# A change to a kernel

A Trainium2 kernel in Tile for eight cores. Each change is traced through the code before it is run; then its result is given, and at the end why.

## The inputs

From the reference program:

~~~python
kernel_name = 'mk_adaln_d1_jaxref_r8_9634cd'
~~~

The reference program's inputs, by name, type and shape, before any split over the cores:

~~~text
L0_attn_hidden_states: bfloat16 [4, 256, 256]
L0_attn_Wq: bfloat16 [256, 2048]
L0_attn_Wk: bfloat16 [256, 2048]
L0_attn_Wv: bfloat16 [256, 2048]
L0_attn_Wo: bfloat16 [2048, 256]
L0_ffn_w_gate: bfloat16 [1024, 256]
L0_ffn_w_up: bfloat16 [1024, 256]
L0_ffn_w_down: bfloat16 [256, 1024]
L0_c: bfloat16 [4, 256]
L0_wmod: bfloat16 [256, 1536]
~~~

## The kernel

This version passes the check below.

~~~python
import concourse.bass as bass
from concourse import mybir
from concourse.libnrt import (
    TRN2_NUM_CORES_PER_NODE,
    PhysicalAddress,
    get_dma_mask_from_physical,
    logical_to_physical_core_id,
)
BF = mybir.dt.bfloat16
F32 = mybir.dt.float32
U32 = mybir.dt.uint32
ALU = mybir.AluOpType
ACTF = mybir.ActivationFunctionType
AX = mybir.AxisListType
NEG = -1.0e30
ROOT_SCALE = 128.0 ** -0.25
EPS = 1e-5
ARMS = 4 * TRN2_NUM_CORES_PER_NODE
def input_shard_spec():
    pair = ("core_a", "core_b")
    return {
        "L0_attn_hidden_states": (pair, None, None),
        "L0_c": (pair, None),
        "L0_attn_Wq": (None, "hbm"),
        "L0_attn_Wk": (None, "hbm"),
        "L0_attn_Wv": (None, "hbm"),
        "L0_attn_Wo": ("hbm", None),
        "L0_ffn_w_gate": (pair + ("hbm",), None),
        "L0_ffn_w_up": (pair + ("hbm",), None),
        "L0_ffn_w_down": (None, pair + ("hbm",)),
    }
WARM, KEEP = 6, 4
ORDER = """Bp3 Bp2 Be3A Bp1 Be2A Vp0 Be1A Sp01 Ve0D Sp11 Bp5 X101 Bp4 Be5A X111 Bp7 X001 Be4A X011 Bp0 E111 Be7D Mp E101
Be0D Sp02 E001 Vp2 Mr Ms X102 E011 Sp00 R01 Vp3 X002 Ve2A N101G Mg Sp10 E002 R11 N001G Ve3D Gp E102 Bp6 N011G
X110 Ge Tp01 R02 X100 Vp1 N102G Be6A N002D X000 Fp N111G E100 Te01 Sp03 E000 Fe H2 Tp02 Xo X103 Ve1A Tp11 Fs H7
R00 X003 E103 Op01 Te11 N000G Sp13 E003 Te02 Op11 X113 N100G Oe01A E110 R03 Op02 N003D N103G X010 Tp00 E113 Wp01
X013 H3 Oe11A Tp03 Te00 Oe02A Sp12 H6 Te03 E010 Op00 X012 Op03 E013 H0 Oe00D Wp11 R10 Wp02 Oe03A X112 N010G Wp00
E012 R13 N110D Wp03 N013D E112 N113G Tp10 Pa R12 Ps Te10 H1 Tp13 N012D Op10 N112D H5 Te13 Tp12 Oe10A Op13 H4
Te12 Wp10 Oe13A Op12 Wp13 Oe12A Rw rp Rp Wp12 D"""
def kernel(tc, ins, outs):
    nc = tc.nc
    x, c = ins["L0_attn_hidden_states"], ins["L0_c"]
    wq, wk, wv, wo = (ins["L0_attn_W" + k] for k in "qkvo")
    wg, wu, wd, wmod = ins["L0_ffn_w_gate"], ins["L0_ffn_w_up"], ins["L0_ffn_w_down"], ins["L0_wmod"]
    out = outs[0]
    PE, ACT, DVE, POOL = (mybir.EngineType.PE, mybir.EngineType.Activation, mybir.EngineType.DVE,
                          mybir.EngineType.Pool)
    with (
        tc.sbuf_pool(name="sb", bufs=1) as sb,
        tc.sbuf_pool(name="wk", bufs=8) as wkp,
        tc.psum_pool(name="ps3", bufs=3) as ps3,
        tc.psum_pool(name="ps", bufs=2) as ps,
        tc.psum_pool(name="ps1", bufs=1) as ps1,
    ):
        def psum(tag, shape, dt=F32):
            pool = {"acc": ps1, "proj": ps3}.get(tag, ps)
            return pool.tile(shape, dt, tag=tag, name=tag)
        xt = sb.tile([128, 2, 256], BF, name="xt")
        nc.sync.dma_start(out=xt[:], in_=x[:, :, :].rearrange("b (t p) d -> p (b t) d", p=128))
        cT = sb.tile([128, 2, 1], BF, name="cT")
        with nc.allow_non_contiguous_dma(reason="tiny"):
            nc.scalar.dma_start(out=cT[:], in_=c[:, :].rearrange("b (k p) -> p k b", p=128))
        nc.scalar.preload_act_table_set("natural_log_exp_and_others")
        wm = sb.tile([128, 2, 1536], BF, name="wm")
        wmv = wmod[:, :].rearrange("(k p) f -> p k f", p=128)
        wqs = sb.tile([128, 2, 1024], BF, name="wqs")
        wks = sb.tile([128, 2, 1024], BF, name="wks")
        wvs = sb.tile([128, 2, 1024], BF, name="wvs")
        wos = sb.tile([128, 8, 256], BF, name="wos")
        wgn = sb.tile([128, 256], BF, name="wgn")
        wun = sb.tile([128, 256], BF, name="wun")
        wdn = sb.tile([128, 2, 128], BF, name="wdn")
        def load_w(dst, src, hh):
            s = slice(512 * hh, 512 * hh + 512)
            nc.sync.dma_start(out=dst[:, :, s], in_=src[:, s].rearrange("(k p) f -> p k f", p=128))
        nc.sync.dma_start(out=wm[:, :, 0:512], in_=wmv[:, :, 0:512])
        load_w(wks, wk, 0)
        load_w(wqs, wq, 0)
        load_w(wvs, wv, 0)
        load_w(wks, wk, 1)
        load_w(wqs, wq, 1)
        nc.sync.dma_start(out=wm[:, :, 512:1536], in_=wmv[:, :, 512:1536])
        load_w(wvs, wv, 1)
        nc.sync.dma_start(out=wos[:], in_=wo[:, :].rearrange("(h p) f -> p h f", p=128))
        nc.sync.dma_start(out=wgn[:], in_=wg[:, :])
        nc.sync.dma_start(out=wun[:], in_=wu[:, :])
        nc.sync.dma_start(out=wdn[:], in_=wd[:, :].rearrange("(k p) f -> p k f", p=128))
        zer = sb.tile([128, 512], BF, name="zer")
        one = sb.tile([128, 2], BF, name="one")
        epst = sb.tile([128, 1], F32, name="epst")
        ident = sb.tile([128, 128], BF, name="ident")
        every = sb.tile([128, 8, 256], BF, name="every")
        part = sb.tile([128, 256], BF, name="part")
        recv = sb.tile([128, 8, 256], BF, name="recv")
        fin = sb.tile([128, 256], BF, name="fin")
        wmine = sb.tile([128, 768], BF, name="wmine")
        wall = sb.tile([128, 8, 768], BF, name="wall")
        st = sb.tile([128, 2, 6], F32, name="st")
        mv = sb.tile([128, 2, 2], F32, name="mv")
        rs = sb.tile([128, 2], F32, name="rs")
        xh = sb.tile([128, 2, 256], BF, name="xh")
        with tc.manual_schedule(engines={POOL}):
            nc.gpsimd.memset(ident[:].bitcast(U32), 0)
            nc.gpsimd.affine_select(out=ident[:], in_=ident[:], pattern=[[-1, 128]], compare_op=ALU.not_equal,
                                    fill=1.0, base=0, channel_multiplier=1)
            pid_p = nc.gpsimd.partition_id()
            half_p = nc.gpsimd.snap(pid_p % 2)
            nc.gpsimd.memset(every[:].rearrange("p r d -> p (r d)").bitcast(U32), 0)
        def ln_rstd(out, var, nm):
            lv = sb.tile([128, var.shape[1]], F32, name=nm)
            nc.scalar.activation(lv[:], var, ACTF.Ln, bias=epst[:])
            nc.scalar.activation(out, lv[:], ACTF.Exp, scale=-0.5)
        es = sb.tile([128, 2], F32, name="es")
        sl = sb.tile([128, 2], F32, name="sl")
        shl = sb.tile([128, 2, 2], BF, name="shl")
        def mod_matmuls(j0, n, plus_one=()):
            mp = psum("pt", [128, n, 2])
            for j in range(n):
                for k in range(2):
                    nc.tensor.matmul(mp[:, j, :], wm[:, k, 128 * (j0 + j):128 * (j0 + j) + 128], shl[:, k, :],
                                     start=(k == 0), stop=(k == 1 and j not in plus_one))
                if j in plus_one:
                    nc.tensor.matmul(mp[:, j, :], ident[:], one[:], start=False, stop=True)
            return mp
        def modulate(dst, tps, m):
            nc.vector.tensor_scalar(dst[:, 0, :], tps[0][:], m[:, 2:3], m[:, 0:1], ALU.mult, ALU.add)
            nc.scalar.activation(dst[:, 1, :], tps[1][:], ACTF.Identity, bias=m[:, 1:2], scale=m[:, 3:4])
        with tc.collective(replica_groups=[list(range(8))], shared_outs=[wall[:], recv[:], every[:]], sems=3) as cc:
            hT = sb.tile([128, 2, 256], BF, name="hT")
            m1 = sb.tile([128, 4], F32, name="m1")
            warm = psum("s", [128, 512])
            with tc.manual_schedule(engines={PE, DVE}):
                nc.vector.memset(zer[:].bitcast(U32), 0)
                nc.vector.memset(epst[:], EPS)
                nc.vector.memset(one[:, 0:1], 1.0)
                nc.vector.memset(one[:, 1:2], 0.0)
                pid = nc.vector.partition_id()
                half = nc.vector.snap(pid % 2)
                half_t = nc.tensor.snap(nc.tensor.partition_id() % 2)
                own_t = nc.tensor.snap(half_t * 128)
                oth_t = nc.tensor.snap(128 - half_t * 128)
                peer = nc.vector.snap(nc.s_assert_within(
                    pid + 1 - half * 2, 0, 7,
                    skip_runtime_bounds_check_because="p^1 of a core index below 8 is below 8") * 256)
                for _ in range(WARM):
                    nc.tensor.matmul(warm[:], zer[:, 0:128], zer[:], start=True, stop=True)
                for t in range(2):
                    nc.vector.bn_stats(st[:, t, :], xt[:, t, :])
                nc.scalar.activation(es[:], cT[:, :, 0], ACTF.Exp, scale=-1.0)
                nc.vector.tensor_scalar(es[:], es[:], 1.0, None, ALU.add)
                nc.vector.bn_aggr(mv[:, 0, :], st[:, 0, :])
                nc.vector.reciprocal(es[:], es[:])
                nc.vector.bn_aggr(mv[:, 1, :], st[:, 1, :])
                ln_rstd(rs[:], mv[:, :, 1], "lv1")
                nc.vector.tensor_mul(sl[:], es[:], cT[:, :, 0])
                nc.vector.tensor_scalar(xh[:, 0, :], xt[:, 0, :], mv[:, 0, 0:1], None, ALU.subtract)
                nc.vector.tensor_copy(shl[:, :, 0], sl[:])
                nc.vector.tensor_scalar(xh[:, 1, :], xt[:, 1, :], mv[:, 1, 0:1], None, ALU.subtract)
                nc.vector.tensor_sub(shl[:, :, 1], sl[:], shl[:, :, 0])
                mp = mod_matmuls(0, 4, plus_one=(2, 3))
                dg = sb.tile([128, 2, 128], BF, name="dg")
                for t in range(2):
                    nc.vector.tensor_scalar(dg[:, t, :], ident[:], rs[:, t:t + 1], None, ALU.mult)
                tps = []
                for k in range(2):
                    tp = psum("proj", [128, 256])
                    for t, at in ((0, oth_t), (1, own_t)):
                        nc.tensor.matmul(tp[:, bass.ds(at, 128)], xh[:, t, 128 * k:128 * k + 128], dg[:, t, :],
                                         start=True, stop=True)
                    tps.append(tp)
                nc.vector.tensor_reduce(m1[:], mp[:], AX.X, ALU.add)
                modulate(hT, tps, m1)
            mask = sb.tile([128, 2, 256], BF, name="mask")
            maskq = sb.tile([128, 2, 256], BF, name="maskq")
            nc.gpsimd.memset(mask[:].rearrange("p a b -> p (a b)").bitcast(U32), 0)
            for t in range(2):
                m = mask[:, t, :]
                nc.gpsimd.affine_select(out=m, in_=m, pattern=[[-1, 256]], compare_op=ALU.is_ge, fill=NEG,
                                        base=31 + 128 * t, channel_multiplier=1)
                nc.gpsimd.affine_select(out=m, in_=m, pattern=[[1, 256]], compare_op=ALU.is_ge, fill=NEG,
                                        base=31 - 128 * t, channel_multiplier=-1)
                nc.gpsimd.memset(mask[:, t, 0:16], 0.0)
            nc.gpsimd.memset(mask[0:16, 0, :], 0.0)
            mflat = mask[:].rearrange("p a b -> p (a b)")
            for i in range(2):
                for j in range(2):
                    a0 = 256 * (1 - i) + 128 * (1 - j)
                    a1 = 256 * i + 128 * j
                    nc.gpsimd.tensor_copy(maskq[:, i, 128 * j:128 * j + 128],
                                          mflat[:, bass.ds(half_p * (a1 - a0) + a0, 128)])
            x_own = sb.tile([128, 256], BF, name="x_own")
            nc.gpsimd.tensor_copy(x_own[:], xt[:].rearrange("p t d -> p (t d)")[:, bass.ds(half_p * 256, 256)])
            qk = sb.tile([128, 8, 512], BF, name="qk")
            v = sb.tile([128, 2, 1024], BF, name="v")
            wog = sb.tile([128, 8, 256], BF, name="wog")
            wdg = sb.tile([128, 8, 256], BF, name="wdg")
            st_s, st_P, st_pT, st_oT = {}, {}, {}, {}
            acc = {}
            tiles = {}
            def evac(engine, dst, src, scale=None):
                if engine == "A":
                    if scale is None:
                        nc.scalar.copy(dst, src)
                    else:
                        nc.scalar.activation(dst, src, ACTF.Copy, scale=scale)
                elif scale is None:
                    nc.vector.tensor_copy(dst, src)
                else:
                    nc.vector.tensor_scalar(dst, src, scale, None, ALU.mult)
            def Bp(h):
                p = tiles["B", h] = psum("proj", [128, 512])
                cols = slice(128 * h, 128 * h + 128)
                for k in range(2):
                    for i, (w, dst) in enumerate(((wks, p[:, 256:512]), (wqs, p[:, 0:256]))):
                        nc.tensor.matmul(dst, w[:, k, cols], hT[:, k, :], start=(k == 0 and i == 0),
                                         stop=(k == 1 and i == 1), skip_group_check=True)
            def Be(h, engine):
                evac(engine, qk[:, h, :], tiles["B", h][:], ROOT_SCALE)
            def Vp(i):
                hh, t = divmod(i, 2)
                p = tiles["V", i] = psum("proj", [128, 512])
                for k in range(2):
                    nc.tensor.matmul(p[:], hT[:, k, 128 * t:128 * t + 128], wvs[:, k, 512 * hh:512 * hh + 512],
                                     start=(k == 0), stop=(k == 1))
            def Ve(i, engine):
                hh, t = divmod(i, 2)
                evac(engine, v[:, t, 512 * hh:512 * hh + 512], tiles["V", i][:])
            def Sp(ph, q):
                s = tiles["S", ph, q] = psum("s", [128, 2, 256])
                for j in range(2):
                    h = 2 * q + j
                    nc.tensor.matmul(s[:, j, :], qk[:, h, 128 * ph:128 * ph + 128], qk[:, h, 256:512],
                                     start=True, stop=True)
                for nm, shape, dt in (("nm", [128, 2], F32), ("sm", [128, 2], F32), ("ri", [128, 2], F32),
                                      ("neg", [128, 2, 256], F32),
                                      ("P", [128, 2, 256], BF), ("Pn", [128, 2, 256], BF)):
                    tiles[nm, ph, q] = wkp.tile(shape, dt, name=nm)
            def X(j, ph, q):
                nc.vector.tensor_tensor_reduce(tiles["neg", ph, q][:, j, :], tiles["S", ph, q][:, j, :],
                                               maskq[:, ph, :], -1.0, 3.0e38, ALU.add, ALU.min,
                                               tiles["nm", ph, q][:, j:j + 1])
            def E(j, ph, q):
                nc.scalar.activation(tiles["P", ph, q][:, j, :], tiles["neg", ph, q][:, j, :], ACTF.Exp,
                                     bias=tiles["nm", ph, q][:, j:j + 1], scale=-1.0,
                                     accum_out=tiles["sm", ph, q][:, j:j + 1])
            def R(ph, q):
                nc.vector.reciprocal(tiles["ri", ph, q][:], tiles["sm", ph, q][:])
            def N(j, ph, q, engine):
                P, Pn, ri = (tiles[nm, ph, q] for nm in ("P", "Pn", "ri"))
                if engine == "G":
                    nc.gpsimd.tensor_tensor(Pn[:, j, :], P[:, j, :], ri[:, j:j + 1].to_broadcast([128, 256]), ALU.mult)
                else:
                    nc.vector.tensor_scalar(Pn[:, j, :], P[:, j, :], ri[:, j:j + 1], None, ALU.mult)
            def Tp(ph, q):
                tp = tiles["T", ph, q] = psum("pt", [128, 2, 2, 128], BF)
                for j in range(2):
                    for k in range(2):
                        nc.tensor.transpose(tp[:, j, k, :], tiles["Pn", ph, q][:, j, 128 * k:128 * k + 128], ident[:])
            def Te(ph, q):
                pT = tiles["pT", ph, q] = wkp.tile([128, 2, 2, 128], BF, name="pT")
                nc.vector.tensor_copy(pT[:].bitcast(U32), tiles["T", ph, q][:].bitcast(U32))
            def Op(ph, q):
                o = tiles["O", ph, q] = psum("proj", [128, 2, 128])
                for j in range(2):
                    h = 2 * q + j
                    for k in range(2):
                        nc.tensor.matmul(o[:, j, :], v[:, k, 128 * h:128 * h + 128], tiles["pT", ph, q][:, j, k, :],
                                         start=(k == 0), stop=(k == 1))
            def Oe(ph, q, engine):
                oT = tiles["oT", ph, q] = wkp.tile([128, 2, 128], BF, name="oT")
                evac(engine, oT[:], tiles["O", ph, q][:])
            def Xo():
                acc[1] = psum("proj", [128, 1, 256])
                nc.tensor.matmul(acc[1][:, 0, :], ident[:], x_own[:], start=True, stop=False, skip_group_check=True)
            def Wp(ph, q, first=False, last=False):
                if ph == 0 and first:
                    acc[0] = psum("acc", [128, 1, 256])
                w = wog if ph else wos
                for j in range(2):
                    nc.tensor.matmul(acc[ph][:, 0, :], tiles["oT", ph, q][:, j, :], w[:, 2 * q + j, :],
                                     start=(ph == 0 and first and j == 0), stop=(last and j == 1),
                                     skip_group_check=True)
            def Pa():
                nc.vector.tensor_tensor(part[:], acc[0][:, 0, :], grow[:, 0:256], ALU.mult)
            def Ps():
                sent["part"] = cc.remote_dma_broadcast_einops(recv[:], part[:], remote_sem=cc.sems[1],
                                                              repeat="R p f -> S p R f")
            sent = {}
            msc = sb.tile([128, 4], F32, name="msc")
            grow = sb.tile([128, 512], BF, name="grow")
            gc = sb.tile([128, 2, 2, 1], BF, name="gc")
            m2 = sb.tile([128, 8], F32, name="m2")
            def Mp():
                tiles["M"] = mod_matmuls(4, 8)
            def Mr():
                nc.vector.tensor_reduce(m2[:], tiles["M"][:], AX.X, ALU.add)
            def Mg():
                g_in = m2[:].rearrange("p (a b) -> p a b", b=2)[:, 0:4:3, :]
                gt = sb.tile([128, 2, 2], F32, name="gt")
                gs = sb.tile([128, 2, 2], F32, name="gs")
                nc.vector.tensor_scalar(gt[:], g_in, 0.25, -0.25, ALU.max, ALU.add)
                nc.vector.tensor_scalar(gs[:], g_in, 0.0, 0.5, ALU.is_ge, ALU.mult)
                nc.vector.tensor_add(gt[:], gt[:], gs[:])
                nc.vector.scalar_tensor_tensor(gc[:, :, :, 0], g_in, -0.25, gt[:], ALU.min, ALU.add)
            def Ms():
                nc.gpsimd.tensor_copy(msc[:, 0:2], m2[:, 2:4])
                nc.gpsimd.tensor_scalar(msc[:, 2:4], m2[:, 4:6], 1.0, None, ALU.add)
            def Gp():
                gp = tiles["G"] = psum("pt", [128, 512])
                for i in range(4):
                    nc.tensor.matmul(gp[:, 128 * i:128 * i + 128], gc[:, i // 2, i % 2, :].to_broadcast([128, 128]),
                                     ident[:], start=True, stop=True)
            def Ge():
                nc.scalar.copy(grow[:], tiles["G"][:])
            def H(h):
                nc.gpsimd.tensor_tensor(wog[:, h, :], wos[:, h, :], grow[:, 0:256], ALU.mult)
            def Rw():
                cc.wait_inc(cc.sems[1], sent["part"], acquire=[recv[:]])
            def rp():
                tiles["rp"] = sb.tile([128, 256], BF, name="rp")
                nc.vector.tensor_copy(tiles["rp"][:], recv[:].rearrange("p r d -> p (r d)")[:, bass.ds(peer, 256)])
            def Rp(last=False):
                nc.tensor.matmul(acc[1][:, 0, :], ident[:], tiles["rp"][:], start=False, stop=last,
                                 skip_group_check=True)
            def Fp():
                tp = tiles["F"] = psum("pt", [128, 768], BF)
                for i, (src, k) in enumerate(((wgn, 0), (wgn, 1), (wun, 0), (wun, 1))):
                    nc.tensor.transpose(tp[:, 128 * i:128 * i + 128], src[:, 128 * k:128 * k + 128], ident[:])
                for k in range(2):
                    nc.tensor.transpose(tp[:, 512 + 128 * k:640 + 128 * k], wdn[:, k, :], ident[:])
            def Fe():
                nc.vector.tensor_copy(wmine[:].bitcast(U32), tiles["F"][:].bitcast(U32))
            def Fs():
                sent["w"] = cc.remote_dma_broadcast_einops(wall[:], wmine[:], remote_sem=cc.sems[0],
                                                           repeat="R p f -> S p R f")
            def D():
                cc.wait_inc(cc.sems[0], sent["w"], acquire=[wall[:]])
                for r in range(4):
                    nc.gpsimd.tensor_tensor(wdg[:, 2 * r:2 * r + 2, :], wall[:, 2 * r:2 * r + 2, 512:768],
                                            grow[:, None, 256:512].to_broadcast([128, 2, 256]), ALU.mult)
            stages = dict(Bp=Bp, Be=Be, Vp=Vp, Ve=Ve, Sp=Sp, X=X, E=E, R=R, N=N, Tp=Tp, Te=Te, Op=Op, Oe=Oe, Xo=Xo, Wp=Wp,
                          Pa=Pa, Ps=Ps, Mp=Mp, Mr=Mr, Mg=Mg, Ms=Ms, Gp=Gp, Ge=Ge, H=H, Rw=Rw, rp=rp, Rp=Rp, Fp=Fp, Fe=Fe,
                          Fs=Fs, D=D)
            order = ORDER.split()
            sums = ([i for i in order if i.startswith("Wp0")], [i for i in order if i.startswith("Wp1") or i == "Rp"])
            with tc.manual_schedule(engines={PE, POOL, DVE, ACT}):
                for item in order:
                    name = item.rstrip("ADG0123456789") or item
                    rest = item[len(name):]
                    args = [int(ch) if ch.isdigit() else ch for ch in rest]
                    kw = {}
                    if name == "Wp":
                        seq = sums[args[0]]
                        kw = dict(first=item == seq[0], last=item == seq[-1])
                    elif name == "Rp":
                        kw = dict(last=item == sums[1][-1])
                    stages[name](*args, **kw)
                x2 = acc[1]
                warm2 = psum("s", [128, 512])
                for _ in range(KEEP):
                    nc.tensor.matmul(warm2[:], zer[:, 0:128], zer[:], start=True, stop=True)
                st2 = sb.tile([128, 6], F32, name="st2")
                mv2 = sb.tile([128, 2], F32, name="mv2")
                rs2 = sb.tile([128, 1], F32, name="rs2")
                nc.vector.bn_stats(st2[:], x2[:, 0, :])
                nc.vector.bn_aggr(mv2[:], st2[:])
                ln_rstd(rs2[:], mv2[:, 1:2], "lv2")
                silu_first = sb.tile([128, 1], F32, name="silu_first")
                nc.scalar.activation(silu_first[:], rs2[:], ACTF.Silu)
                h2 = sb.tile([128, 256], BF, name="h2")
                nc.vector.tensor_scalar(h2[:], x2[:, 0, :], mv2[:, 0:1], None, ALU.subtract)
                dg2 = sb.tile([128, 128], BF, name="dg2")
                nc.vector.tensor_scalar(dg2[:], ident[:], rs2[:], None, ALU.mult)
                h2T = sb.tile([128, 2, 128], BF, name="h2T")
                tps = []
                for k in range(2):
                    tp = psum("pt", [128, 128])
                    nc.tensor.matmul(tp[:], h2[:, 128 * k:128 * k + 128], dg2[:], start=True, stop=True)
                    tps.append(tp)
                nc.tensor.matmul(warm2[:], zer[:, 0:128], zer[:], start=True, stop=True)
                for k in range(2):
                    nc.vector.tensor_scalar(h2T[:, k, :], tps[k][:], msc[:, 2 + k:3 + k], msc[:, k:k + 1],
                                            ALU.mult, ALU.add)
                gd = sb.tile([128, 8, 128], BF, name="gd")
                sgs = []
                def ffn_mm(p, q, off, k):
                    for i in range(2):
                        nc.tensor.matmul(p[:, i, :], wall[:, 2 * q + i, off + 128 * k:off + 128 * k + 128], h2T[:, k, :],
                                         start=(k == 0 and i == 0), stop=(k == 1 and i == 1), skip_group_check=True)
                def ffn_silu(p):
                    sg = wkp.tile([128, 2, 128], BF, name="sg")
                    nc.scalar.activation(sg[:], p[:], ACTF.Silu)
                    sgs.append(sg)
                def ffn_gate(q):
                    p = psum("s", [128, 2, 128])
                    for k in range(2):
                        ffn_mm(p, q, 0, k)
                    ffn_silu(p)
                def ffn_up(q):
                    p = psum("proj" if q < 3 else "pt", [128, 2, 128])
                    for k in range(2):
                        ffn_mm(p, q, 256, k)
                    for i in ((slice(0, 2),) if q < 3 else (slice(0, 1), slice(1, 2))):
                        nc.vector.tensor_tensor(gd[:, 2 * q + i.start:2 * q + i.stop, :], sgs[q][:, i, :], p[:, i, :],
                                                ALU.mult)
                firsts = [psum("s", [128, 2, 128]) for _ in range(2)]
                for k in range(2):
                    for q in range(2):
                        ffn_mm(firsts[q], q, 0, k)
                for p in firsts:
                    ffn_silu(p)
                for item in "u0 g2 u1 g3 u2 u3".split():
                    (ffn_gate if item[0] == "g" else ffn_up)(int(item[1]))
                for hb in range(8):
                    nc.tensor.matmul(x2[:, 0, :], gd[:, hb, :], wdg[:, hb, :], start=False, stop=(hb == 7),
                                     skip_group_check=True)
            nc.vector.tensor_copy(fin[:], x2[:, 0, :])
            for arm in tc.SwitchCoreId([POOL], n=ARMS):
                rank = arm.logical % 8
                src = int(arm) % TRN2_NUM_CORES_PER_NODE
                dst = logical_to_physical_core_id(arm.logical - rank, arm.node_id_4, trn_type="TRN2")
                pa = PhysicalAddress.from_phys(dst)
                engines = get_dma_mask_from_physical(src, dst)
                cc.remote_dma(every[:, rank, :], fin[:], remote_sem=cc.sems[2], pid=pa.pnc, routing_id=pa.rid,
                              dma_engine_mask=engines)
                if rank == 0:
                    total = sum(
                        bin(get_dma_mask_from_physical(
                            logical_to_physical_core_id(arm.logical + r, arm.node_id_4, trn_type="TRN2"), dst)).count("1")
                        for r in range(8))
                    cc.wait_inc(cc.sems[2], total, acquire=[every[:]])
        nc.sync.dma_start(out=out[:, :, :].flatten_outer_dims().rearrange("(r p) f -> p r f", r=8, p=128), in_=every[:])
~~~

## The check

Each version is built for the chip and then run in the instruction-level simulator with its race detector on. The run must end, and the outputs must be finite and agree with the reference within bounds. A version can fail by a data race, a semaphore race, a deadlock, NaN or inf, wrong values, a read of memory that it has not written, or a refusal by the build. The simulator fills memory that was never written with NaN and refuses most reads of bytes that still belong to an earlier tile. Tile gives a tile its slot at its first write; tiles of one tag take their slots in the order in which the code first writes them, while other ready work may be reordered; a deadlock over slots is found when the kernel is built.

## Change 1, to the kernel above

~~~diff
--- before.py
+++ after.py
@@ -29,7 +29,7 @@
         "L0_ffn_w_up": (pair + ("hbm",), None),
         "L0_ffn_w_down": (None, pair + ("hbm",)),
     }
-WARM, KEEP = 6, 4
+WARM, KEEP, DFIRST = 6, 4, 3
 ORDER = """Bp3 Bp2 Be3A Bp1 Be2A Vp0 Be1A Sp01 Ve0D Sp11 Bp5 X101 Bp4 Be5A X111 Bp7 X001 Be4A X011 Bp0 E111 Be7D Mp E101
 Be0D Sp02 E001 Vp2 Mr Ms X102 E011 Sp00 R01 Vp3 X002 Ve2A N101G Mg Sp10 E002 R11 N001G Ve3D Gp E102 Bp6 N011G
 X110 Ge Tp01 R02 X100 Vp1 N102G Be6A N002D X000 Fp N111G E100 Te01 Sp03 E000 Fe H2 Tp02 Xo X103 Ve1A Tp11 Fs H7
@@ -87,7 +87,7 @@
         nc.sync.dma_start(out=wdn[:], in_=wd[:, :].rearrange("(k p) f -> p k f", p=128))
         zer = sb.tile([128, 512], BF, name="zer")
         one = sb.tile([128, 2], BF, name="one")
-        epst = sb.tile([128, 1], F32, name="epst")
+        expo = sb.tile([128, 4], F32, name="expo")
         ident = sb.tile([128, 128], BF, name="ident")
         every = sb.tile([128, 8, 256], BF, name="every")
         part = sb.tile([128, 256], BF, name="part")
@@ -100,16 +100,15 @@
         rs = sb.tile([128, 2], F32, name="rs")
         xh = sb.tile([128, 2, 256], BF, name="xh")
         with tc.manual_schedule(engines={POOL}):
+            nc.gpsimd.memset(expo[:, 0:2], -0.5)
+            nc.gpsimd.memset(expo[:, 2:4], -1.0)
             nc.gpsimd.memset(ident[:].bitcast(U32), 0)
             nc.gpsimd.affine_select(out=ident[:], in_=ident[:], pattern=[[-1, 128]], compare_op=ALU.not_equal,
                                     fill=1.0, base=0, channel_multiplier=1)
             pid_p = nc.gpsimd.partition_id()
             half_p = nc.gpsimd.snap(pid_p % 2)
-            nc.gpsimd.memset(every[:].rearrange("p r d -> p (r d)").bitcast(U32), 0)
-        def ln_rstd(out, var, nm):
-            lv = sb.tile([128, var.shape[1]], F32, name=nm)
-            nc.scalar.activation(lv[:], var, ACTF.Ln, bias=epst[:])
-            nc.scalar.activation(out, lv[:], ACTF.Exp, scale=-0.5)
+        def ln_rstd(out, var):
+            nc.gpsimd.scalar_tensor_tensor(out, var, EPS, expo[:, 0:var.shape[1]], ALU.add, ALU.pow)
         es = sb.tile([128, 2], F32, name="es")
         sl = sb.tile([128, 2], F32, name="sl")
         shl = sb.tile([128, 2, 2], BF, name="shl")
@@ -129,11 +128,24 @@
             hT = sb.tile([128, 2, 256], BF, name="hT")
             m1 = sb.tile([128, 4], F32, name="m1")
             warm = psum("s", [128, 512])
-            with tc.manual_schedule(engines={PE, DVE}):
+            mask = sb.tile([128, 2, 256], BF, name="mask")
+            maskq = sb.tile([128, 2, 256], BF, name="maskq")
+            x_own = sb.tile([128, 256], BF, name="x_own")
+            def mask_rows(t):
+                m = mask[:, t, :]
+                nc.gpsimd.affine_select(out=m, in_=m, pattern=[[-1, 256]], compare_op=ALU.is_ge, fill=NEG,
+                                        base=31 + 128 * t, channel_multiplier=1)
+                nc.gpsimd.affine_select(out=m, in_=m, pattern=[[1, 256]], compare_op=ALU.is_ge, fill=NEG,
+                                        base=31 - 128 * t, channel_multiplier=-1)
+                nc.gpsimd.memset(mask[:, t, 0:16], 0.0)
+                if t == 0:
+                    nc.gpsimd.memset(mask[0:16, 0, :], 0.0)
+            with tc.manual_schedule(engines={PE, DVE, ACT, POOL}):
                 nc.vector.memset(zer[:].bitcast(U32), 0)
-                nc.vector.memset(epst[:], EPS)
                 nc.vector.memset(one[:, 0:1], 1.0)
                 nc.vector.memset(one[:, 1:2], 0.0)
+                nc.vector.memset(every[:].rearrange("p r d -> p (r d)").bitcast(U32), 0)
+                nc.gpsimd.memset(mask[:].rearrange("p a b -> p (a b)").bitcast(U32), 0)
                 pid = nc.vector.partition_id()
                 half = nc.vector.snap(pid % 2)
                 half_t = nc.tensor.snap(nc.tensor.partition_id() % 2)
@@ -144,23 +156,22 @@
                     skip_runtime_bounds_check_because="p^1 of a core index below 8 is below 8") * 256)
                 for _ in range(WARM):
                     nc.tensor.matmul(warm[:], zer[:, 0:128], zer[:], start=True, stop=True)
+                mask_rows(0)
+                nc.scalar.activation(es[:], cT[:, :, 0], ACTF.Exp, scale=-1.0)
+                nc.gpsimd.scalar_tensor_tensor(es[:], es[:], 1.0, expo[:, 2:4], ALU.add, ALU.pow)
+                nc.gpsimd.tensor_tensor(sl[:], es[:], cT[:, :, 0], ALU.mult)
+                nc.gpsimd.tensor_copy(shl[:, :, 0], sl[:])
                 for t in range(2):
                     nc.vector.bn_stats(st[:, t, :], xt[:, t, :])
-                nc.scalar.activation(es[:], cT[:, :, 0], ACTF.Exp, scale=-1.0)
-                nc.vector.tensor_scalar(es[:], es[:], 1.0, None, ALU.add)
-                nc.vector.bn_aggr(mv[:, 0, :], st[:, 0, :])
-                nc.vector.reciprocal(es[:], es[:])
-                nc.vector.bn_aggr(mv[:, 1, :], st[:, 1, :])
-                ln_rstd(rs[:], mv[:, :, 1], "lv1")
-                nc.vector.tensor_mul(sl[:], es[:], cT[:, :, 0])
-                nc.vector.tensor_scalar(xh[:, 0, :], xt[:, 0, :], mv[:, 0, 0:1], None, ALU.subtract)
-                nc.vector.tensor_copy(shl[:, :, 0], sl[:])
-                nc.vector.tensor_scalar(xh[:, 1, :], xt[:, 1, :], mv[:, 1, 0:1], None, ALU.subtract)
-                nc.vector.tensor_sub(shl[:, :, 1], sl[:], shl[:, :, 0])
-                mp = mod_matmuls(0, 4, plus_one=(2, 3))
+                for t in range(2):
+                    nc.vector.bn_aggr(mv[:, t, :], st[:, t, :])
+                for t in range(2):
+                    nc.vector.tensor_scalar(xh[:, t, :], xt[:, t, :], mv[:, t, 0:1], None, ALU.subtract)
+                ln_rstd(rs[:], mv[:, :, 1])
+                nc.gpsimd.tensor_tensor(shl[:, :, 1], sl[:], shl[:, :, 0], ALU.subtract)
                 dg = sb.tile([128, 2, 128], BF, name="dg")
-                for t in range(2):
-                    nc.vector.tensor_scalar(dg[:, t, :], ident[:], rs[:, t:t + 1], None, ALU.mult)
+                nc.scalar.activation(dg[:, 0, :], ident[:], ACTF.Copy, scale=rs[:, 0:1])
+                nc.vector.tensor_scalar(dg[:, 1, :], ident[:], rs[:, 1:2], None, ALU.mult)
                 tps = []
                 for k in range(2):
                     tp = psum("proj", [128, 256])
@@ -168,28 +179,19 @@
                         nc.tensor.matmul(tp[:, bass.ds(at, 128)], xh[:, t, 128 * k:128 * k + 128], dg[:, t, :],
                                          start=True, stop=True)
                     tps.append(tp)
+                    if k == 0:
+                        mp = mod_matmuls(0, 4, plus_one=(2, 3))
                 nc.vector.tensor_reduce(m1[:], mp[:], AX.X, ALU.add)
                 modulate(hT, tps, m1)
-            mask = sb.tile([128, 2, 256], BF, name="mask")
-            maskq = sb.tile([128, 2, 256], BF, name="maskq")
-            nc.gpsimd.memset(mask[:].rearrange("p a b -> p (a b)").bitcast(U32), 0)
-            for t in range(2):
-                m = mask[:, t, :]
-                nc.gpsimd.affine_select(out=m, in_=m, pattern=[[-1, 256]], compare_op=ALU.is_ge, fill=NEG,
-                                        base=31 + 128 * t, channel_multiplier=1)
-                nc.gpsimd.affine_select(out=m, in_=m, pattern=[[1, 256]], compare_op=ALU.is_ge, fill=NEG,
-                                        base=31 - 128 * t, channel_multiplier=-1)
-                nc.gpsimd.memset(mask[:, t, 0:16], 0.0)
-            nc.gpsimd.memset(mask[0:16, 0, :], 0.0)
-            mflat = mask[:].rearrange("p a b -> p (a b)")
-            for i in range(2):
-                for j in range(2):
-                    a0 = 256 * (1 - i) + 128 * (1 - j)
-                    a1 = 256 * i + 128 * j
-                    nc.gpsimd.tensor_copy(maskq[:, i, 128 * j:128 * j + 128],
-                                          mflat[:, bass.ds(half_p * (a1 - a0) + a0, 128)])
-            x_own = sb.tile([128, 256], BF, name="x_own")
-            nc.gpsimd.tensor_copy(x_own[:], xt[:].rearrange("p t d -> p (t d)")[:, bass.ds(half_p * 256, 256)])
+                mask_rows(1)
+                mflat = mask[:].rearrange("p a b -> p (a b)")
+                for i in range(2):
+                    for j in range(2):
+                        a0 = 256 * (1 - i) + 128 * (1 - j)
+                        a1 = 256 * i + 128 * j
+                        nc.gpsimd.tensor_copy(maskq[:, i, 128 * j:128 * j + 128],
+                                              mflat[:, bass.ds(half_p * (a1 - a0) + a0, 128)])
+                nc.gpsimd.tensor_copy(x_own[:], xt[:].rearrange("p t d -> p (t d)")[:, bass.ds(half_p * 256, 256)])
             qk = sb.tile([128, 8, 512], BF, name="qk")
             v = sb.tile([128, 2, 1024], BF, name="v")
             wog = sb.tile([128, 8, 256], BF, name="wog")
@@ -335,9 +337,10 @@
                                                            repeat="R p f -> S p R f")
             def D():
                 cc.wait_inc(cc.sems[0], sent["w"], acquire=[wall[:]])
-                for r in range(4):
-                    nc.gpsimd.tensor_tensor(wdg[:, 2 * r:2 * r + 2, :], wall[:, 2 * r:2 * r + 2, 512:768],
-                                            grow[:, None, 256:512].to_broadcast([128, 2, 256]), ALU.mult)
+                for r in range(DFIRST):
+                    wdg_piece(r)
+            def wdg_piece(r):
+                nc.gpsimd.tensor_tensor(wdg[:, r, :], wall[:, r, 512:768], grow[:, 256:512], ALU.mult)
             stages = dict(Bp=Bp, Be=Be, Vp=Vp, Ve=Ve, Sp=Sp, X=X, E=E, R=R, N=N, Tp=Tp, Te=Te, Op=Op, Oe=Oe, Xo=Xo, Wp=Wp,
                           Pa=Pa, Ps=Ps, Mp=Mp, Mr=Mr, Mg=Mg, Ms=Ms, Gp=Gp, Ge=Ge, H=H, Rw=Rw, rp=rp, Rp=Rp, Fp=Fp, Fe=Fe,
                           Fs=Fs, D=D)
@@ -359,18 +362,20 @@
                 warm2 = psum("s", [128, 512])
                 for _ in range(KEEP):
                     nc.tensor.matmul(warm2[:], zer[:, 0:128], zer[:], start=True, stop=True)
+                silu_first = sb.tile([128, 1], F32, name="silu_first")
+                nc.scalar.activation(silu_first[:], one[:, 0:1], ACTF.Silu)
                 st2 = sb.tile([128, 6], F32, name="st2")
                 mv2 = sb.tile([128, 2], F32, name="mv2")
                 rs2 = sb.tile([128, 1], F32, name="rs2")
                 nc.vector.bn_stats(st2[:], x2[:, 0, :])
                 nc.vector.bn_aggr(mv2[:], st2[:])
-                ln_rstd(rs2[:], mv2[:, 1:2], "lv2")
-                silu_first = sb.tile([128, 1], F32, name="silu_first")
-                nc.scalar.activation(silu_first[:], rs2[:], ACTF.Silu)
+                ln_rstd(rs2[:], mv2[:, 1:2])
+                for r in range(DFIRST, 8):
+                    wdg_piece(r)
                 h2 = sb.tile([128, 256], BF, name="h2")
                 nc.vector.tensor_scalar(h2[:], x2[:, 0, :], mv2[:, 0:1], None, ALU.subtract)
                 dg2 = sb.tile([128, 128], BF, name="dg2")
-                nc.vector.tensor_scalar(dg2[:], ident[:], rs2[:], None, ALU.mult)
+                nc.scalar.activation(dg2[:], ident[:], ACTF.Copy, scale=rs2[:])
                 h2T = sb.tile([128, 2, 128], BF, name="h2T")
                 tps = []
                 for k in range(2):
@@ -378,9 +383,8 @@
                     nc.tensor.matmul(tp[:], h2[:, 128 * k:128 * k + 128], dg2[:], start=True, stop=True)
                     tps.append(tp)
                 nc.tensor.matmul(warm2[:], zer[:, 0:128], zer[:], start=True, stop=True)
-                for k in range(2):
-                    nc.vector.tensor_scalar(h2T[:, k, :], tps[k][:], msc[:, 2 + k:3 + k], msc[:, k:k + 1],
-                                            ALU.mult, ALU.add)
+                nc.vector.tensor_scalar(h2T[:, 0, :], tps[0][:], msc[:, 2:3], msc[:, 0:1], ALU.mult, ALU.add)
+                nc.scalar.activation(h2T[:, 1, :], tps[1][:], ACTF.Identity, bias=msc[:, 1:2], scale=msc[:, 3:4])
                 gd = sb.tile([128, 8, 128], BF, name="gd")
                 sgs = []
                 def ffn_mm(p, q, off, k):
@@ -392,7 +396,7 @@
                     nc.scalar.activation(sg[:], p[:], ACTF.Silu)
                     sgs.append(sg)
                 def ffn_gate(q):
-                    p = psum("s", [128, 2, 128])
+                    p = psum("pt" if q == 2 else "s", [128, 2, 128])
                     for k in range(2):
                         ffn_mm(p, q, 0, k)
                     ffn_silu(p)
~~~

### Trace

1. Hunks in order.
 - Constant `DFIRST = 3` added.
 - `epst` replaced by `expo` [128,4] F32.
 - In the first POOL block: two `expo` memsets added, the `every` memset removed. `ln_rstd` becomes one `nc.gpsimd.scalar_tensor_tensor` with `ALU.pow`.
 - `mask`, `maskq`, `x_own` are declared earlier, with a helper `mask_rows`. The first manual block now covers PE, DVE, ACT and POOL. `every` is zeroed on DVE inside the collective.
 - The `es`/`sl`/`shl` chain moves to Pool. `dg[:, 0, :]` moves to ACT. `mp` (tag `pt`) is issued between the two `proj` tiles.
 - The mask tail and `x_own` go inside the manual block.
 - `D` does three single-row pieces of `wdg`; five more follow `rs2`.
 - `silu_first` reads `one` and is issued earlier. `dg2` and `h2T[:, 1, :]` go to ACT.
 - `ffn_gate(2)` uses tag `pt`.

2. Names. Does anything still read `epst`? Its reader was the `Ln` activation in `ln_rstd`, now gone, and its memset is also gone. `ln_rstd` has two parameters, and both calls pass two. `wdg_piece` is defined after `D` in the same scope, but `D` runs only from the ORDER loop, later. Closed.

3. `expo`. Columns 0:2 hold -0.5 and 2:4 hold -1.0, written first on Pool. `rs` uses `var = mv[:, :, 1]`, shape [128,2], so `expo[:, 0:2]`; `rs2` uses `mv2[:, 1:2]`, so `expo[:, 0:1]`. The result is (var + 1e-5)^-0.5, the same value as exp(-0.5 ln(var+eps)). `es` becomes (exp(-c)+1)^-1, the sigmoid as before. The bases are positive, so pow gives no NaN. All operands are F32 in SBUF, and the Trainium skill's bar on Pool is PSUM: `mv2` is SBUF, written by DVE from the PSUM tile `x2`. Whether Pool takes `pow` in this instruction the skill does not say; no printed line shows a refusal.

4. The first block's orders.
 - DVE: memsets, stats of `xt`, two aggregates, two `xh`, `dg[:, 1, :]`, reduce, modulate half 0.
 - ACT: `es` Exp, `dg[:, 0, :]`, modulate half 1.
 - Pool: mask memset, `mask_rows(0)`, `es` pow, `sl`, `shl` hi, `rs`, `shl` lo, `mask_rows(1)`, `maskq`, `x_own`.
 - PE: warm, tp0, mp, tp1.
 Is there a cycle? Pool `es` waits on ACT's first item, which waits only on the `cT` load. Pool `rs` waits on DVE aggregates, which wait only on `xt`. ACT `dg` waits on `rs`. PE tp0 waits on `xh` and both `dg` slices; mp waits on `shl`, `ident`, `one`, `wm`. DVE reduce waits on mp. No engine waits on something behind its own waiter. Closed.

5. Reads of the new Pool chain. `shl` lo reads `sl` and `shl` hi, both written earlier on Pool. Pool cores are not barriers to each other by the Trainium skill (GPSIMD Engine Reference), but each of these ops, and the mask ops, reads the partitions it writes, so each core follows its own order; Tile adds waits besides. `mask_rows(0)` clears `mask[0:16, 0, :]` before `mask_rows(1)`; the latter touches only t=1, so the final mask is unchanged. `maskq` copies come after both.

6. PSUM in that block. tp0 and tp1 take two of three `proj` banks, mp one of two `pt` banks. Does mp between them break a group? Every tp matmul has start and stop True, and each column group of mp closes before the next starts, with `plus_one` stopping on the third matmul. mp lies in a separate bank. Closed.

7. `every`. The memset was before `with tc.collective(... shared_outs=[wall[:], recv[:], every[:]]`, and is now inside, so a peer told that the buffers are ready could in principle write `every` before the memset. Does anything order them? The target is rank 0. Its DVE order is: `every` memset in the first block, then much later `Pa`. `Ps` sends `part`, which `Pa` wrote. Each peer's `Rw` waits `sent["part"]` on `cc.sems[1]`, then `rp`, `Rp`, the FFN, `fin`, then `cc.remote_dma(every[:, rank, :], fin[:] ...)`.
 `peer` selects only one rank's slice from `recv`, so does the wait really cover rank 0? `Ps` is a broadcast to all eight slices of `recv`, and the wait acquires the whole `recv[:]`, with one count for the broadcast. So every sender's part, rank 0's included, has arrived first. DVE is a strict FIFO by the Trainium skill (TensorE page), and the memset's semaphore tick precedes that of `Pa`. A happens-before path exists on every core.

8. Other ranks read `every` in the final DMA: it depends on the DVE memset through Tile, and rank 0 has `acquire=[every[:]]`. Whether the builder minds a local write of a shared output inside the scope cannot be seen; nothing printed forbids it. `memset` of zero as uint32 covers 2048 bf16 = 1024 words, complete.

9. ACT operands. `activation(dg[:, 0, :], ident[:], ACTF.Copy, scale=rs[:, 0:1])` has a [128,1] F32 scale; the ScalarE page allows scale as a per-partition pointer. Copy, Identity and similar fillers are in every set, so `dg2` after `silu_first` needs no unsafe table. `silu_first` reads `one[:, 0:1]`, which DVE wrote early. `dg` is split between two engines by slice; SBUF, no bank matter.

10. `wdg`. `D` acquires `wall`, then pieces 0, 1, 2; after `rs2` pieces 3 to 7, r = 7 last: eight slices of [128,256], the same product with `grow[:, 256:512]`. The closing matmuls read `wdg[:, hb, :]` for 0..7; Tile orders them. Pool's `rs2` waits on `bn_aggr`, which waits on the end of `x2` sums on PE; PE's last sum does not wait on Pool's later work. No cycle.

11. Slots in the tail. `pt`: h2T tps[0], tps[1], then g2, then u3. g2 waits for DVE's `h2T[:, 0, :]`, u3 for ACT's `h2T[:, 1, :]`; both come before the silus in their queues. `s`: warm2, firsts 0, firsts 1, g3; firsts 1 waits on warm2's last PE use, already issued; g3 waits on firsts 0's silu. `proj`: x2 holds one of three; u0, u1 take two, u2 waits for u0's DVE product, which needs `sgs[0]`. `sgs` is appended in order 0, 1, 2, 3. ACT goes `h2T` half 1, silu f0, f1, g2, g3: each needs PE work already queued. No slot cycle.

12. `h2T` half 1 on ACT: bias `msc[:, 1:2]`, scale `msc[:, 3:4]`, as in the replaced loop for k=1. ACT reads the tps[1] bank and DVE the tps[0] bank: different banks. `dg2` scaled by `rs2`: same values.

13. Weighing. No value, slot or ordering fault was found. The riskiest new access is the DVE write of `every` inside the collective, closed by `cc.wait_inc(cc.sems[1], sent["part"], acquire=[recv[:]])` behind DVE's `Pa`. The remaining doubt is legality of `pow` on Pool, which no printed line contradicts. A pass is the forecast.

Verdict before the run: it passes the check (chance of passing: 75 in 100).

### Result

The version was refused by the build.

~~~text
ValueError: I-197: Engine Pool is invalid for TensorScalarPtr instruction. Must be DVE. A scalar_tensor_tensor runs only on the Vector engine (DVE), and the compiler refuses the program. Use nc.vector.scalar_tensor_tensor
~~~

## Trying a fix

The message says that `scalar_tensor_tensor`, built as `TensorScalarPtr`, runs only on DVE and was given engine Pool. Change 1 brings in two such calls on `nc.gpsimd`: the body of `ln_rstd`, used for `rs` and `rs2`, and the line that forms `es` from `expo[:, 2:4]`. Which call was refused first is not shown, and both carry the slip; the one in `Mg` is already on `nc.vector`. Each needs an addition of a constant and a power with a tensor exponent. A repair that keeps this work on Pool, where the change puts it, has to supply both there in legal forms. The kernel that passed has Pool `tensor_scalar` with `ALU.add` in `Ms` and Pool `tensor_tensor` in `H`. Moving the calls to DVE would also change the queue orders that the change arranged.

~~~diff
--- before.py
+++ after.py
@@ -109,5 +109,6 @@
             half_p = nc.gpsimd.snap(pid_p % 2)
         def ln_rstd(out, var):
-            nc.gpsimd.scalar_tensor_tensor(out, var, EPS, expo[:, 0:var.shape[1]], ALU.add, ALU.pow)
+            nc.gpsimd.tensor_scalar(out, var, EPS, None, ALU.add)
+            nc.gpsimd.tensor_tensor(out, out, expo[:, 0:var.shape[1]], ALU.pow)
         es = sb.tile([128, 2], F32, name="es")
         sl = sb.tile([128, 2], F32, name="sl")
@@ -159,5 +160,6 @@
                 mask_rows(0)
                 nc.scalar.activation(es[:], cT[:, :, 0], ACTF.Exp, scale=-1.0)
-                nc.gpsimd.scalar_tensor_tensor(es[:], es[:], 1.0, expo[:, 2:4], ALU.add, ALU.pow)
+                nc.gpsimd.tensor_scalar(es[:], es[:], 1.0, None, ALU.add)
+                nc.gpsimd.tensor_tensor(es[:], es[:], expo[:, 2:4], ALU.pow)
                 nc.gpsimd.tensor_tensor(sl[:], es[:], cT[:, :, 0], ALU.mult)
                 nc.gpsimd.tensor_copy(shl[:, :, 0], sl[:])
~~~

No `scalar_tensor_tensor` is left on Pool, and the pairs give the same values in the same places of the queue. The in-place second instruction reads only partitions that it writes, and Tile orders the pair. No tile or slot is added. The remaining risk is `ALU.pow` in a Pool `tensor_tensor`, which no printed line uses, and a fault that the refusal hid, such as the `every` memset inside the collective. Neither outweighs a pass. Chance of passing: 76 in 100.

The patched version passed the check.

The run confirms that Pool accepts both pairs, `ALU.pow` in `tensor_tensor` included, and that no hidden fault stops the check; the patched version was not run on a chip. The patch cures the fault and keeps the work on Pool. It gives up only the fusion: each call is now two Pool instructions. No run tested either hunk alone, and the code shows no other place to mend.

## Why change 1 failed

What decides the case is which engine may run the instruction, and the rule comes from the build's message: a `scalar_tensor_tensor` belongs to the Vector engine. The operation `ALU.pow`, the shapes and the placement in SBUF are not what was refused. Before the change nothing here could break the rule, because the starting kernel's only such call, in `Mg`, is on `nc.vector`.

On a chip. The build refuses this version, so no program exists and nothing reaches a chip.

The trace in hindsight. Step 3 stopped at the right lines and let them through. It asked whether Pool takes `pow` "in this instruction" and went on because "no printed line shows a refusal". The absence of a refusal was used as permission. Step 13 then narrowed the doubt to "legality of `pow` on Pool", although the instruction was at fault and the operation was not: the patched version runs `pow` on Pool in another instruction.

The printed code gave a warning but no proof: Pool computes elsewhere with `tensor_tensor`, `tensor_scalar`, `tensor_copy`, `memset` and `affine_select`, while the starting kernel's sole `scalar_tensor_tensor` is `nc.vector.scalar_tensor_tensor(gc[:, :, :, 0], ...)`.

Step 7 says that each peer's `Rw` waits. By default `cc.wait_inc` executes nothing and holds no engine; the read of `recv` in `rp`, which `acquire=` covers, is what waits. The ordering path that the step draws survives.

Step 11 places both `h2T` writes "before the silus in their queues". The silus run on ACT alone; on DVE, `h2T[:, 0, :]` comes before the products in `ffn_up`. No slot cycle follows from the slip.

To carry over. When a change moves a fused Vector-engine call such as `scalar_tensor_tensor` to `nc.gpsimd`, check that Pool accepts that instruction itself, apart from whether its ALU operation and memory are legal there; an instruction the kernel issues only on `nc.vector` leaves that question open.
